# A change to a kernel

A Trainium2 kernel in raw Bass. Each change is traced through the code before it is run; then its result is given, and at the end why.

## The inputs

From the reference program:

~~~python
kernel_name = 'mk_lm_tower_d1_tok_ids256_r4_cce5fc'
~~~

The reference program's inputs, by name, type and shape:

~~~text
x: int32 [128, 128]
L0_tok_emb_table: float32 [129, 64]
L0_tok_W_in: float32 [64, 64]
L0_tok_b_oah: float32 [64]
L0_attn_w_qkv: float32 [768, 64]
L0_attn_w_out: float32 [64, 256]
L0_attn_b_out: float32 [64]
L0_ffn_gamma: float32 [64]
L0_ffn_beta: float32 [64]
L0_ffn_Wr: float32 [64, 8]
L0_ffn_br: float32 [8]
L0_ffn_W1: float32 [8, 64, 128]
L0_ffn_b1: float32 [8, 128]
L0_ffn_W2: float32 [8, 128, 64]
L0_ffn_b2: float32 [8, 64]
~~~

## The kernel

This version passes the check below. Parts that the changes do not touch are left out, as marked.

~~~python
from contextlib import ExitStack
import concourse.bass as bass
from concourse import mybir
F32 = mybir.dt.float32
F32R = mybir.dt.float32r
BF16 = mybir.dt.bfloat16
I32 = mybir.dt.int32
ALU = mybir.AluOpType
ACT = mybir.ActivationFunctionType
AX = mybir.AxisListType
B, T, C = 128, 128, 64
HEADS, DH = 4, 64
E, H = 8, 128
GB = 4
NG = B // GB
GT = GB * T
VROWS = T + 1
ROW = 3 * C // 2 + C
SCALE = DH ** -0.5
EPS_LN = 1e-5
EPS_NRM = 1e-12
BIG = 3.0e38
def live(unit, count=NG):
    return not isinstance(unit, int) or 0 <= unit < count
def ge(eng, sem, value):
    if not isinstance(value, int) or value > 0:
        eng.wait_ge(sem, value)
def build_program(nc, x, emb_ext, w_in_t, b_oah, w_qkv, w_out_t, b_out, gamma, beta, w_r, b_r,
                  w1, b1_t, w2, b2, out):
    with ExitStack() as ctx:
        def sb(name, shape, dt=F32):
            return ctx.enter_context(nc.sbuf_tensor(name, shape, dt))
        def ps(name):
            return ctx.enter_context(nc.psum_tensor(name, [128, 512], F32))
        def sem(name):
            return ctx.enter_context(nc.semaphore(name))
        def ring(name, shape, dt=F32, n=2):
            return [sb(f"{name}{i}", shape, dt) for i in range(n)]
        ident = sb("ident", [128, 128])
# ... lines 40 to 42 left out
        minus_half = sb("minus_half", [128, GB])
# ... lines 44 to 46 left out
        maskT = sb("maskT", [T, B])
        start_f = sb("start_f", [1, B])
        start_i = sb("start_i", [1, B], I32)
        emb_f = sb("emb_f", [128, 2, C])
        emb_rest = sb("emb_rest", [128, 2, C])
        emb_tab = sb("emb_tab", [128, 2, ROW])
        emb0 = sb("emb0", [1, C])
        emb0_sq = sb("emb0_sq", [1, C])
        nrm0 = sb("nrm0", [C, B])
        w_in_sb = sb("w_in_sb", [C, C])
        b_oah_bc = sb("b_oah_bc", [128, C])
        b_out_bc = sb("b_out_bc", [128, C])
        qkv = sb("qkv", [DH, 3 * HEADS, 2, C])
        wo = sb("wo", [DH, HEADS, C])
        m_hi = sb("m_hi", [128, HEADS * C], F32R)
        m_lo = sb("m_lo", [128, HEADS * C], F32R)
# ... lines 63 to 65 left out
        w1_hi = sb("w1_hi", [128, E, H], F32R)
        w1_lo = sb("w1_lo", [128, E, H], F32R)
        b1_sb = sb("b1_sb", [H, E])
        w2_sb = sb("w2_sb", [H, E, C])
        b2_diag = sb("b2_diag", [GB * E, GB * C])
        wr_f = sb("wr_f", [128, E])
        wr_split = sb("wr_split", [128, 2, E], F32R)
        br_bc = sb("br_bc", [128, E])
        gamma2 = sb("gamma2", [128, 1])
        beta2 = sb("beta2", [128, 1])
        descend = sb("descend", [128, GB, E])
        resid = sb("resid", [T, B, C])
        ids = ring("ids", [128, GT], I32)
        pe_rows = ring("pe_rows", [T, GB, ROW])
        rel = ring("rel", [T, GB, T], BF16)
        n2 = ring("n2", [C, GB])
        n2g = ring("n2g", [C, GB])
        rn = ring("rn", [C, GB])
        p1s = ring("p1s", [C, GT])
        cnt = ring("cnt", [T, GB])
        rcnt = ring("rcnt", [T, GB])
        h0 = ring("h0", [T, GB, C])
        hcur = ring("hcur", [T, GB, C])
        hsum = ring("hsum", [T, GB])
        nmean = ring("nmean", [T, GB])
# ... lines 91 to 95 left out
        xn = ring("xn", [T, GB, 2, C])
# ... lines 97 to 108 left out
        xs2 = ring("xs2", [128, GT], F32R)
# ... lines 110 to 128 left out
        hT = ring("hT", [H, E, GT])
# ... lines 130 to 133 left out
        table = nc.dram_tensor("table", (256, ROW), F32, kind="Internal").ap()
        S = [ps("psS0"), ps("psS1")]
        PT = [ps("psT0"), ps("psT1")]
        O = [ps("psO0"), ps("psO1")]
        M = [ps("psM0"), ps("psM1")]
        s_ld_x, s_ld_emb, s_ld_att, s_ld_ffn = (sem(n) for n in ("ld_x", "ld_emb", "ld_att", "ld_ffn"))
        s_const, s_zero, s_one = sem("const"), sem("zero"), sem("one")
        s_causal = sem("causal_done")
        s_xflt, s_xT, s_keyT, s_len, s_start, s_startf = (sem(n) for n in ("xflt", "xTd", "keyT", "len", "start", "startf"))
        s_emb, s_table, s_e0, s_n0, s_nrm0 = (sem(n) for n in ("emb", "tabled", "e0", "n0", "nrm0d"))
        s_fold, s_split, s_w1 = sem("fold"), sem("split"), sem("w1split")
        s_b2z = sem("b2z")
        s_ids = [sem("ids_a"), sem("ids_b")]
        s_rows = [sem("rows_a"), sem("rows_b")]
        (s_rel, pe_n2, s_n2, s_n2g, s_rn, pe_p1, s_p1s, pe_o1, s_cnt, s_rcnt, s_h0, s_h, s_hsum, s_nmean,
         s_xc, s_sq, s_vsum, s_var, s_rstd, s_xn, s_base_h) = (
            sem(f"a_{n}") for n in ("rel", "pe_n2", "n2", "n2g", "rn", "pe_p1", "p1s", "pe_o1", "cnt", "rcnt", "h0",
                                    "h", "hsum", "nmean", "xc", "sq", "vsum", "var", "rstd", "xn", "base_h"))
# ... lines 152 to 155 left out
        (b_hsum, b_nmean, b_xc, b_sq, b_vsum, b_var, b_rstd, b_xn, bpe_d, b_xT, b_xhi, b_xs) = (
            sem(f"b_{n}") for n in ("hsum", "nmean", "xc", "sq", "vsum", "var", "rstd", "xn", "pe_d", "xT", "xhi", "xs"))
        (bpe_lg, b_lg, b_top, b_eq, b_rank, b_best, b_hot1, b_rest, b_top2, b_eq2, b_rank2, b_best2, b_hot2,
         b_gap, b_th, b_wfirst, b_hdif, b_hmul, b_w, bpe_wT, b_wT, bpe_yb, b_base) = (
            sem(f"b_{n}") for n in ("pe_lg", "lg", "top", "eq", "rank", "best", "hot1", "rest", "top2", "eq2", "rank2",
                                    "best2", "hot2", "gap", "th", "wfirst", "hdif", "hmul", "w", "pe_wT", "wT",
                                    "pe_yb", "base"))
        (bpe_l1, b_gelu, bpe_y, b_prod, b_moe, b_final) = (
            sem(f"b_{n}") for n in ("pe_l1", "gelu", "pe_y", "prod", "moe", "out"))
        s_heads2 = sem("a_heads2")
        b_whalf, b_lg_part = sem("b_whalf"), sem("b_lg_part")
        s_store = [sem("store_a"), sem("store_b")]
        block = ctx.enter_context(nc.Block())
        ids_flat = x.rearrange("b t -> (b t)")
        LOOP_A = (4, 30)
        STEPS_A = NG + 2
        LOOP_B = (4, 32)
        HALVES = (0, 64)
        FFN_LOADED = 16 * (11 + GB)
        STEPS_B = NG + 3
        def sweep(eng, step, loop, steps):
            for k in range(loop[0]):
                step(k, k % 2)
            with eng.Fori(loop[0] // 2, loop[1] // 2) as i:
                step(2 * i, 0)
                step(2 * i + 1, 1)
            for k in range(loop[1], steps):
                step(k, k % 2)
        @block.sync
        def _(sp):
            sp.dma_start(x_int[:], x).then_inc(s_ld_x, 16)
            sp.dma_start(emb_f[:], emb_ext.rearrange("(c p) n -> p c n", p=128)).then_inc(s_ld_emb, 16)
            sp.dma_start(emb0[:], emb_ext[T:T + 1, :]).then_inc(s_ld_emb, 16)
            for d in range(2):
                sp.dma_start(qkv[:, :, d, :], w_qkv.rearrange("(c e) d -> e c d", e=DH)).then_inc(s_ld_att, 16)
            sp.dma_start(wo[:], w_out_t.rearrange("(h e) o -> e h o", e=DH)).then_inc(s_ld_att, 16)
            sp.dma_start(w_in_sb[:], w_in_t).then_inc(s_ld_att, 16)
            sp.dma_start(b_oah_bc[:], b_oah.partition_broadcast(128)).then_inc(s_ld_att, 16)
            sp.dma_start(b_out_bc[:], b_out.partition_broadcast(128)).then_inc(s_ld_att, 16)
            sp.wait_ge(s_emb, 1)
            sp.dma_start(table.rearrange("(c p) n -> p c n", p=128), emb_tab[:]).then_inc(s_table, 16)
            sp.wait_ge(s_table, 16)
            sp.wait_ge(s_start, 1)
            def step(k, par):
                ge(sp, s_rel, k - 1)
                sp.dma_start(ids[par][:], ids_flat[bass.ds(k * GT, GT)].partition_broadcast(128)) \
                  .then_inc(s_ids[par], 16)
                ge(sp, pe_p1, k - 1)
                for b in range(GB):
                    first = sp.value_load(start_i[0:1, bass.ds(k * GB + b, 1)], min_val=0, max_val=T)
                    sp.dma_start(pe_rows[par][:, b, :], table[bass.ds(first, T), :]).then_inc(s_rows[par], 16)
            sweep(sp, step, (2, NG), NG)
            def store(k, par):
                ge(sp, b_final, k + 1)
                sp.dma_start(out[bass.ds(k * GB, GB)].rearrange("b t c -> t b c"), yout[par][:]) \
                  .then_inc(s_store[par], 16)
            sweep(sp, store, (2, NG), NG)
            for par in range(2):
                sp.wait_ge(s_store[par], 16 * NG // 2)
        @block.gpsimd
        def _(pool):
# ... lines 217 to 222 left out
            pool.affine_select(out=causal[:], in_=causal[:], compare_op=ALU.is_ge, fill=0.0, base=0,
                               pattern=[[-1, T]], channel_multiplier=1).then_inc(s_causal, 1)
            pool.memset(b2_diag[:], 0.0).then_inc(s_b2z, 1)
            pool.dma_start(w1_f[0:C], w1.rearrange("e d h -> d e h")).then_inc(s_ld_ffn, 16)
            pool.dma_start(w1_f[C:128], w1.rearrange("e d h -> d e h")).then_inc(s_ld_ffn, 16)
            pool.dma_start(b1_sb[:], b1_t).then_inc(s_ld_ffn, 16)
            pool.dma_start(w2_sb[:], w2.rearrange("e h c -> h e c")).then_inc(s_ld_ffn, 16)
            pool.dma_start(br_bc[:], b_r.partition_broadcast(128)).then_inc(s_ld_ffn, 16)
            for d in range(2):
                pool.dma_start(wr_f[d * C:d * C + C], w_r).then_inc(s_ld_ffn, 16)
                pool.dma_start(gamma2[d * C:d * C + C], gamma.unsqueeze(1)).then_inc(s_ld_ffn, 16)
                pool.dma_start(beta2[d * C:d * C + C], beta.unsqueeze(1)).then_inc(s_ld_ffn, 16)
            pool.wait_ge(s_b2z, 1)
            for b in range(GB):
                pool.dma_start(b2_diag[b * E:b * E + E, b * C:b * C + C], b2).then_inc(s_ld_ffn, 16)
            pool.wait_ge(s_split, 1)
            pool.wait_ge(s_ld_att, 96)
            def add_pair(m_attn, col, par):
                ge(pool, s_on, 2 * m_attn + 2)
                ge(pool, s_attn, m_attn - 1)
                pool.tensor_tensor(heads2[par][:], onorm[par][:, :, 0:2, :], onorm[par][:, :, 2:4, :], ALU.add) \
                    .then_inc(s_heads2, 1)
                pool.wait_ge(s_heads2, m_attn + 1)
                ge(pool, s_h1, m_attn - 1)
                pool.tensor_tensor(attn[par][:], heads2[par][:, :, 0, :], heads2[par][:, :, 1, :], ALU.add) \
                    .then_inc(s_attn, 1)
                pool.wait_ge(s_attn, m_attn + 1)
                dst = resid[:, bass.ds(col, 2), :]
                pool.tensor_tensor(dst, dst, attn[par][:], ALU.add).then_inc(s_h1, 1)
            def step(k, par):
                a = k - 2
                if live(k):
                    ge(pool, s_p1s, k - 1)
                    pool.wait_ge(s_n2g, k + 1)
                    pool.tensor_tensor(rn[par][:], n2g[par][:], minus_half[0:C, :], ALU.pow).then_inc(s_rn, 1)
                if live(a - 1):
                    ge(pool, s_base_h, a)
                    add_pair(2 * (a - 1), (a - 1) * GB, 0)
                if live(k):
                    pool.wait_ge(s_h0, k + 1)
                    ge(pool, s_hsum, k - 1)
                    ge(pool, s_base_h, k - 1)
                    pool.tensor_tensor(hcur[par][:], h0[par][:], b_oah_bc[:].unsqueeze(1).broadcast_to([T, GB, C]),
                                       ALU.add).then_inc(s_h, 1)
                    pool.wait_ge(s_h, k + 1)
                    pool.tensor_tensor(resid[:, bass.ds(k * GB, GB), :], hcur[par][:],
                                       b_out_bc[:].unsqueeze(1).broadcast_to([T, GB, C]), ALU.add).then_inc(s_base_h, 1)
                    pool.wait_ge(s_nmean, k + 1)
                    ge(pool, s_xn, k - 1)
                    pool.tensor_tensor(xc[par][:], hcur[par][:], nmean[par][:].unsqueeze(2).broadcast_to([T, GB, C]),
                                       ALU.add).then_inc(s_xc, 1)
                    ge(pool, s_vsum, k - 1)
                    pool.wait_ge(s_xc, k + 1)
                    pool.tensor_tensor(sq[par][:], xc[par][:], xc[par][:], ALU.mult).then_inc(s_sq, 1)
                if live(a - 1):
                    add_pair(2 * (a - 1) + 1, (a - 1) * GB + 2, 1)
                if live(k):
                    pool.wait_ge(s_var, k + 1)
                    pool.tensor_tensor(rstd[par][:], var[par][:], minus_half[:], ALU.pow).then_inc(s_rstd, 1)
            sweep(pool, step, LOOP_A, STEPS_A + 1)
            def expert_step(k, par):
                opp = 1 - par
                if live(k):
                    pool.wait_ge(b_nmean, k + 1)
                    ge(pool, b_xn, k - 1)
                    pool.tensor_tensor(xc[par][:], resid[:, bass.ds(k * GB, GB), :],
                                       nmean[par][:].unsqueeze(2).broadcast_to([T, GB, C]), ALU.add).then_inc(b_xc, 1)
                    ge(pool, b_vsum, k - 1)
                    pool.wait_ge(b_xc, k + 1)
                    pool.tensor_tensor(sq[par][:], xc[par][:], xc[par][:], ALU.mult).then_inc(b_sq, 1)
                if live(k - 2):
                    g = k - 2
                    pool.wait_ge(b_th, g + 1)
                    pool.tensor_tensor(whalf[par][:], th[par][:], half[:], ALU.mult).then_inc(b_whalf, 1)
                    pool.wait_ge(b_whalf, g + 1)
                    ge(pool, b_hmul, g - 1)
                    pool.tensor_tensor(wfirst[par][:], whalf[par][:], half[:], ALU.add).then_inc(b_wfirst, 1)
                    pool.wait_ge(b_hot2, g + 1)
                    pool.tensor_tensor(hdif[par][:], hot1[par][:], hot2[par][:], ALU.subtract).then_inc(b_hdif, 1)
                    pool.wait_ge(b_hdif, g + 1)
                    pool.wait_ge(b_wfirst, g + 1)
                    pool.tensor_tensor(hmul[par][:], hdif[par][:],
                                       wfirst[par][:].unsqueeze(2).broadcast_to([T, GB, E]), ALU.mult).then_inc(b_hmul, 1)
                    ge(pool, b_prod, 4 * (g - 1))
                    ge(pool, bpe_wT, g - 1)
                    pool.wait_ge(b_hmul, g + 1)
                    pool.tensor_tensor(wfull[par][:], hmul[par][:], hot2[par][:], ALU.add).then_inc(b_w, 1)
                if live(k):
                    pool.wait_ge(b_var, k + 1)
                    pool.tensor_tensor(rstd[par][:], var[par][:], minus_half[:], ALU.pow).then_inc(b_rstd, 1)
                if live(k - 3):
                    g = k - 3
                    pool.wait_ge(b_moe, 4 * (g + 1))
                    pool.wait_ge(b_base, g + 1)
                    ge(pool, s_store[opp], 8 * (g - opp))
                    pool.tensor_tensor(yout[opp][:], moe[opp][:], base[opp][:], ALU.add).then_inc(b_final, 1)
            pool.wait_ge(s_xn, NG)
            sweep(pool, expert_step, LOOP_B, STEPS_B)
        @block.tensor
        def _(pe):
            pe.wait_ge(s_const, 1)
            pe.wait_ge(s_xflt, 1)
            pe.transpose(M[0][:, 0:B], x_flt[:], ident[:]).then_inc(s_xT, 1)
            pe.wait_ge(s_keyT, 2)
            pe.matmul(M[1][0:1, 0:B], ones_col[:], maskT[:], start=True, stop=True).then_inc(s_len, 1)
            pe.wait_ge(s_startf, 1)
            pe.wait_ge(s_e0, 1)
            pe.matmul(O[0][0:C, 0:B], emb0_sq[:], start_f[:], start=True, stop=True).then_inc(s_n0, 1)
            pe.wait_ge(s_ld_att, 96)
            for h in range(HEADS):
                pe.matmul(S[0][:, h * C:h * C + C], qkv[:, h, :, :], qkv[:, HEADS + h, 0, :], start=True, stop=True)
            for h in range(HEADS):
                last = pe.matmul(S[1][:, h * C:h * C + C], qkv[:, 2 * HEADS + h, :, :], wo[:, h, :],
                                 start=True, stop=True)
            last.then_inc(s_fold, 1)
            pe.wait_ge(s_split, 1)
            pe.wait_ge(s_nrm0, 1)
            pe.wait_ge(s_keyT, 3)
            def dots(s, b, par, a):
                q = b % 2
                if b == 0:
                    ge(pe, s_z, a + 1)
                ge(pe, s_exp, s - 1)
                for p in range(2):
                    last = pe.matmul(S[q][:, 2 * p * T:2 * p * T + 2 * T], z[p][par][:, b * T:b * T + T],
                                     xdiag[par][:, b, :, :], start=True, stop=True)
                last.then_inc(pe_dots, 1)
            def turn(s, q):
                ge(pe, s_exp, s + 1)
                ge(pe, s_pt, s - 1)
                for h in range(HEADS):
                    last = pe.transpose(PT[q][:, h * T:h * T + T], prob[q][:, h, :], ident[:])
                last.then_inc(pe_t, 1)
            def weigh(s, b, par, g):
                q = b % 2
                if b == 0:
                    ge(pe, s_u01, g + 1)
                    ge(pe, s_u23, g + 1)
                ge(pe, s_pt, s + 1)
                ge(pe, s_on, s - 1)
                for h in range(HEADS):
                    for t in HALVES:
                        last = pe.matmul(O[q][t:t + 64, h * (C + 1):(h + 1) * (C + 1)], probT[q][:, h, t:t + 64],
                                         u[par][:, b, h, :], start=True, stop=True)
                last.then_inc(pe_v, 1)
            def step(k, par):
                a, opp = k - 2, 1 - par
                if live(a):
                    dots(4 * a, 0, par, a)
                if live(k):
                    rows = pe_rows[par][:].bitcast(BF16)
                    pe.wait_ge(s_rows[par], 32 * (k - par) + 64)
                    ge(pe, s_u01, k - 1)
                    for b in range(GB):
                        last = pe.matmul(M[1][0:C, b:b + 1], pe_rows[par][:, b, 3 * C // 2:ROW],
                                         maskT[:, bass.ds(k * GB + b, 1)], start=True, stop=True)
                    last.then_inc(pe_n2, 1)
                    pe.wait_ge(s_rel, k + 1)
                    ge(pe, s_u23, k - 1)
                    ge(pe, s_h0, k)
                    for b in range(GB):
                        for part in range(3):
                            last = pe.matmul(M[0][0:C, b * T:b * T + T], rows[:, b, part * C:part * C + C],
                                             rel[par][:, b, :], start=(part == 0), stop=(part == 2))
                    last.then_inc(pe_p1, 1)
                if live(a - 1):
                    turn(4 * a - 1, 1)
                    weigh(4 * a - 2, 2, opp, a - 1)
                if live(k - 1):
                    pe.wait_ge(s_xn, k)
                    ge(pe, s_n2, k + 1 if live(k) else 0)
                    for b in range(GB):
                        last = pe.transpose(M[1][:, b * T:b * T + T], xn[opp][:, b, :, :], ident[:])
                    last.then_inc(pe_d, 1)
                if live(a):
                    dots(4 * a + 1, 1, par, a)
                if live(a):
                    turn(4 * a, 0)
                if live(k):
                    pe.wait_ge(s_p1s, k + 1)
                    for b in range(GB):
                        pe.matmul(M[0][:, GB * C + b:GB * C + b + 1], rel[par][:, b, :], ones_bf[:], start=True, stop=True)
                    for b in range(GB):
                        for t in HALVES:
                            last = pe.matmul(M[0][t:t + 64, b * C:b * C + C], p1s[par][:, b * T + t:b * T + t + 64],
                                             w_in_sb[:], start=True, stop=True)
                    last.then_inc(pe_o1, 1)
                if live(a - 1):
                    weigh(4 * a - 1, 3, opp, a - 1)
                if live(a):
                    dots(4 * a + 2, 2, par, a)
                    turn(4 * a + 1, 1)
# ... lines 415 to 428 left out
                if live(k - 1):
                    pe.wait_ge(s_z, k)
                    for half, done in ((0, pe_u01), (1, pe_u23)):
                        bank = M[1 - half]
                        for b in range(2):
# ... lines 434 to 436 left out
                            last = pe.matmul(dst, xs[opp][:, tok:tok + T], n_lo[:], start=False, stop=True)
                        last.then_inc(done, 1)
                if live(a):
                    weigh(4 * a + 1, 1, par, a)
# ... lines 441 to 445 left out
            pe.wait_ge(s_u23, NG)
            pe.wait_ge(s_ld_ffn, FFN_LOADED)
            pe.wait_ge(s_w1, 2)
            L, Y, Dp, Lg, Wb = S, O, PT[0], PT[1], M[0]
            def expert_step(k, par):
                opp = 1 - par
                for e in range(E):
                    if live(k - 2):
                        g, n = k - 2, 8 * (k - 2) + e
                        if e == 0:
                            pe.wait_ge(b_xs, g + 1)
                        ge(pe, b_gelu, n - 1)
                        pe.matmul(L[e % 2][:], w1_hi[:, e, :], xs2[par][:], start=True, stop=False)
                        pe.matmul(L[e % 2][:], w1_lo[:, e, :], xs2[par][:], start=False, stop=True).then_inc(bpe_l1, 1)
                    if e == 1 and live(k - 1):
                        pe.wait_ge(b_xn, k)
                        ge(pe, b_xT, k - 1)
                        for b in range(GB):
                            last = pe.transpose(Dp[:, b * T:b * T + T], xn[opp][:, b, :, :], ident[:])
                        last.then_inc(bpe_d, 1)
                    if e == 5 and live(k - 1):
                        pe.wait_ge(b_xs, k)
                        ge(pe, b_lg, k - 1)
                        for b in range(GB):
                            last = pe.matmul(Lg[:, b * 2 * E:(b + 1) * 2 * E], xs2[opp][:, b * T:b * T + T], wr_split[:],
                                             start=True, stop=True)
                        last.then_inc(bpe_lg, 1)
                    if e == 5 and live(k - 2):
                        pe.wait_ge(b_w, k - 1)
                        ge(pe, b_base, k - 2)
                        pe.transpose(Wb[0:GB * E, 256:256 + T], wfull[par][:], ident[:]).then_inc(bpe_wT, 1)
                    if e == 7 and live(k - 2):
                        pe.wait_ge(b_wT, k - 1)
                        pe.matmul(Wb[:, 0:GB * C], wT[par][:], b2_diag[:], start=True, stop=True).then_inc(bpe_yb, 1)
                    if live(k - 3):
                        g, b = k - 3, e // 2
                        if e == 0:
                            pe.wait_ge(b_gelu, 8 * (g + 1))
                        if e % 2 == 0:
                            ge(pe, b_prod, 4 * g + b - 1)
                        for i in range(4 * (e % 2), 4 * (e % 2) + 4):
                            for t in HALVES:
                                last = pe.matmul(Y[b % 2][t:t + 64, i * C:i * C + C],
                                                 hT[opp][:, i, b * T + t:b * T + t + 64], w2_sb[:, i, :],
                                                 start=True, stop=True)
                        if e % 2:
                            last.then_inc(bpe_y, 1)
            sweep(pe, expert_step, LOOP_B, STEPS_B)
        @block.scalar
        def _(act):
            def exps(s, q):
                ge(act, s_nmax, s + 1)
                ge(act, pe_t, s - 1)
                for h in range(HEADS):
                    last = act.activation(prob[q][:, h, :], S[q][:, h * T:h * T + T], ACT.Exp, bias=nmax[q][:, h:h + 1])
                last.then_inc(s_exp, 1)
            def take_turned(s, q):
                ge(act, pe_t, s + 1)
                ge(act, pe_v, s - 1)
                act.copy(probT[q][:], PT[q][:].rearrange("p (h i) -> p h i", h=HEADS)).then_inc(s_pt, 1)
            act.wait_ge(s_split, 1)
            def step(k, par):
                a, opp = k - 2, 1 - par
                if live(a):
                    exps(4 * a, 0)
                if live(a - 1):
                    take_turned(4 * a - 1, 1)
                if live(k - 1):
                    act.wait_ge(pe_d, k)
                    ge(act, pe_dots, 4 * (k - 2))
                    ge(act, s_xs, k - 2)
                    src = M[1][:].rearrange("p (b t) -> p b t", b=GB)
                    act.copy(xdiag[opp][0:C, :, 0, :], src[0:C])
                    act.copy(xdiag[opp][C:128, :, 1, :], src[C:128]).then_inc(s_xdiag, 1)
                if live(a):
                    exps(4 * a + 1, 1)
                if live(a):
                    take_turned(4 * a, 0)
                if live(a):
                    exps(4 * a + 2, 0)
                if live(k - 1):
                    act.wait_ge(pe_z, k)
                    ge(act, pe_dots, 4 * (k - 2))
                    act.copy(z[0][opp][:], M[1][:])
                    act.copy(z[1][opp][:], M[0][:]).then_inc(s_z, 1)
                if live(a):
                    take_turned(4 * a + 1, 1)
                if live(a):
                    exps(4 * a + 3, 1)
                if live(k - 1):
                    act.wait_ge(pe_u01, k)
                    ge(act, pe_v, 4 * (k - 2))
                    act.copy(u[opp][:, 0:2, :, 0:C], M[1][:].rearrange("p (b h c) -> p b h c", b=2, h=HEADS)) \
                       .then_inc(s_u01, 1)
                    act.wait_ge(pe_u23, k)
                    act.copy(u[opp][:, 2:4, :, 0:C], M[0][:].rearrange("p (b h c) -> p b h c", b=2, h=HEADS)) \
                       .then_inc(s_u23, 1)
                if live(a):
                    take_turned(4 * a + 2, 0)
            sweep(act, step, LOOP_A, STEPS_A + 1)
            act.wait_ge(s_ld_ffn, FFN_LOADED)
            def expert_step(k, par):
                opp = 1 - par
                for e in range(E):
                    if live(k - 2):
                        g, n = k - 2, 8 * (k - 2) + e
                        act.wait_ge(bpe_l1, n + 1)
                        if e % 2 == 0:
                            ge(act, bpe_y, 4 * (g - 1))
                        act.activation(hT[par][:, e, :], L[e % 2][:], ACT.Gelu, bias=b1_sb[:, e:e + 1]).then_inc(b_gelu, 1)
                    if e == 2 and live(k - 1):
                        act.wait_ge(bpe_d, k)
                        ge(act, b_xs, k - 2)
                        act.activation(xT[opp][:], Dp[:], ACT.Identity, scale=gamma2[:], bias=beta2[:]).then_inc(b_xT, 1)
                    if e == 3 and live(k - 2):
                        g = k - 2
                        act.wait_ge(b_gap, g + 1)
                        ge(act, b_wfirst, g - 1)
                        act.activation(th[par][:], gap[par][:], ACT.Tanh, scale=0.5).then_inc(b_th, 1)
                    if e == 6 and live(k - 2):
                        act.wait_ge(bpe_wT, k - 1)
                        ge(act, bpe_yb, k - 3)
                        act.copy(wT[par][:], Wb[0:GB * E, 256:256 + T]).then_inc(b_wT, 1)
            L, Dp, Wb = S, PT[0], M[0]
            sweep(act, expert_step, LOOP_B, STEPS_B)
        @block.vector
        def _(dve):
            dve.memset(ones_col[:], 1.0)
            dve.memset(ones_bf[:], 1.0)
            dve.memset(minus_half[:], -0.5)
            dve.memset(half[:], 0.5)
            dve.memset(emb_tab[:], 0.0)
            for r in range(2):
                dve.memset(xdiag[r][:], 0.0)
                dve.memset(u[r][:, :, :, C:C + 1], 1.0)
            for w in (m_lo, n_lo):
                dve.memset(w[C:128].bitcast(F32), 0.0)
# ... lines 583 to 588 left out
            dve.wait_ge(s_xT, 1)
            dve.tensor_scalar(maskT[:], M[0][:, 0:B], 0.0, None, ALU.not_equal).then_inc(s_keyT, 1)
            dve.tensor_scalar(key[:], M[0][:, 0:B], 0.0, -0.5, ALU.is_equal, ALU.mult).then_inc(s_keyT, 1)
            dve.wait_ge(s_keyT, 2)
# ... lines 593 to 598 left out
            dve.wait_ge(s_ld_emb, 32)
            dve.tensor_tensor(emb0_sq[:], emb0[:], emb0[:], ALU.mult).then_inc(s_e0, 1)
            parts = emb_tab[:].bitcast(BF16)
            dve.tensor_copy(parts[:, :, 0:C], emb_f[:]).then_inc(chain, 1)
# ... lines 603 to 606 left out
            dve.tensor_copy(parts[:, :, C:2 * C], emb_rest[:]).then_inc(chain, 1)
            dve.wait_ge(chain, 3)
            dve.tensor_tensor(emb_rest[:], emb_rest[:], parts[:, :, C:2 * C], ALU.subtract).then_inc(chain, 1)
            dve.wait_ge(chain, 4)
            dve.tensor_copy(parts[:, :, 2 * C:3 * C], emb_rest[:]).then_inc(s_emb, 1)
            dve.wait_ge(s_n0, 1)
            dve.tensor_copy(nrm0[:], O[0][0:C, 0:B]).then_inc(s_nrm0, 1)
            dve.wait_ge(s_fold, 1)
            dve.tensor_scalar(m_hi[:], S[0][:, 0:HEADS * C], SCALE, None, ALU.mult)
            dve.tensor_copy(n_hi[:], S[1][:, 0:HEADS * C]).then_inc(chain, 1)
            dve.wait_ge(chain, 5)
            dve.scalar_tensor_tensor(m_lo[0:C], S[0][0:C, 0:HEADS * C], SCALE, m_hi[0:C].bitcast(F32), ALU.mult, ALU.subtract)
            dve.tensor_tensor(n_lo[0:C], S[1][0:C, 0:HEADS * C], n_hi[0:C].bitcast(F32), ALU.subtract).then_inc(s_split, 1)
            def relation(k, par):
                dve.wait_ge(s_ids[par], 8 * (k - par) + 16)
                ge(dve, pe_o1, k - 1)
                for b in range(GB):
                    last = dve.scalar_tensor_tensor(rel[par][:, b, :], ids[par][:, b * T:b * T + T],
                                                    key[:, bass.ds(k * GB + b, 1)], causal[:], ALU.is_equal, ALU.mult)
                last.then_inc(s_rel, 1)
            def maxima(s, q):
                ge(dve, pe_dots, s + 1)
                ge(dve, s_exp, s - 1)
                dve.tensor_reduce(nmax[q][:], S[q][:].rearrange("p (h j) -> p h j", h=HEADS), AX.X, ALU.max,
                                  negate=True).then_inc(s_nmax, 1)
            def combine(s, b, freed):
                q, m, half = b % 2, b // 2, b % 2
                ge(dve, pe_v, s + 1)
                src = O[q][:, 0:HEADS * (C + 1)].rearrange("p (h c) -> p h c", h=HEADS)
                ge(dve, s_on, s - 1)
                if half == 0:
                    ge(dve, s_heads2, freed)
                dve.reciprocal(rden[q][:], src[:, :, C]).then_inc(s_rden, 1)
                ge(dve, s_rden, s + 1)
                dve.tensor_tensor(onorm[m][:, half], src[:, :, 0:C], rden[q][:].unsqueeze(2).broadcast_to([T, HEADS, C]),
                                  ALU.mult).then_inc(s_on, 1)
            dve.wait_ge(s_causal, 1)
            dve.wait_ge(s_keyT, 3)
            relation(0, 0)
            def step(k, par):
                a, opp = k - 2, 1 - par
                if live(a):
                    maxima(4 * a, 0)
                if live(k):
                    dve.wait_ge(pe_n2, k + 1)
                    dve.tensor_tensor(n2[par][:], M[1][0:C, 0:GB], nrm0[:, bass.ds(k * GB, GB)], ALU.add).then_inc(s_n2, 1)
                    ge(dve, s_rn, k - 1)
                    dve.wait_ge(s_n2, k + 1)
                    dve.tensor_scalar(n2g[par][:], n2[par][:], EPS_NRM ** 2, None, ALU.max).then_inc(s_n2g, 1)
                if live(k + 1):
                    relation(k + 1, opp)
                if live(a - 1):
                    combine(4 * a - 2, 2, 2 * a - 2)
                if live(k):
                    dve.wait_ge(pe_p1, k + 1)
                    dve.wait_ge(s_rn, k + 1)
                    ge(dve, pe_o1, k - 1)
                    dve.tensor_tensor(p1s[par][:].rearrange("p (b t) -> p b t", b=GB),
                                      M[0][0:C, :].rearrange("p (b t) -> p b t", b=GB),
                                      rn[par][:].unsqueeze(2).broadcast_to([C, GB, T]), ALU.mult).then_inc(s_p1s, 1)
                if live(a):
                    maxima(4 * a + 1, 1)
                if live(k - 1):
                    dve.wait_ge(s_xdiag, k)
                    ge(dve, pe_u23, k - 2)
                    xs_v = xs[opp][:].rearrange("p (b t) -> p b t", b=GB)
# ... lines 673 to 728 left out
            def bcast(t, n):
                return t[:].unsqueeze(2).broadcast_to([T, GB, n])
            def route_logits(g, r):
                dve.wait_ge(bpe_lg, g + 1)
                ge(dve, b_lg, g)
                parts = Lg[:, 0:2 * GB * E].rearrange("p (b w e) -> p b w e", b=GB, w=2)
                dve.tensor_tensor(lg_part[:], parts[:, :, 1, :], br_bc[:].unsqueeze(1).broadcast_to([T, GB, E]), ALU.add) \
                   .then_inc(b_lg_part, 1)
            def route_logits_sum(g, r):
                ge(dve, b_rest, g - 1)
                dve.wait_ge(b_lg_part, g + 1)
                parts = Lg[:, 0:2 * GB * E].rearrange("p (b w e) -> p b w e", b=GB, w=2)
                dve.tensor_tensor(lg[r][:], lg_part[:], parts[:, :, 0, :], ALU.add).then_inc(b_lg, 1)
            def route_top(g, r):
                ge(dve, b_gap, g - 1)
                dve.wait_ge(b_lg, g + 1)
                dve.tensor_reduce(top[r][:], lg[r][:], AX.X, ALU.max).then_inc(b_top, 1)
            def route_equal(g, r):
                ge(dve, b_rank2, g - 1)
                dve.wait_ge(b_top, g + 1)
                dve.tensor_tensor(eq[r][:], lg[r][:], bcast(top[r], E), ALU.is_equal).then_inc(b_eq, 1)
            def route_rank(g, r):
                ge(dve, b_hot2, g - 1)
                dve.wait_ge(b_eq, g + 1)
                dve.tensor_tensor(rank[r][:], eq[r][:], descend[:], ALU.mult).then_inc(b_rank, 1)
            def route_best(g, r):
                dve.wait_ge(b_rank, g + 1)
                dve.tensor_reduce(best[r][:], rank[r][:], AX.X, ALU.max).then_inc(b_best, 1)
            def route_hot(g, r):
                ge(dve, b_hdif, g - 1)
                dve.wait_ge(b_best, g + 1)
                dve.tensor_tensor(hot1[r][:], rank[r][:], bcast(best[r], E), ALU.is_equal).then_inc(b_hot1, 1)
            def route_rest(g, r):
                ge(dve, b_eq2, g - 1)
                dve.wait_ge(b_hot1, g + 1)
                dve.scalar_tensor_tensor(rest[r][:], hot1[r][:], -BIG, lg[r][:], ALU.mult, ALU.add).then_inc(b_rest, 1)
            def route_top2(g, r):
                dve.wait_ge(b_rest, g + 1)
                dve.tensor_reduce(top2[r][:], rest[r][:], AX.X, ALU.max).then_inc(b_top2, 1)
            def route_equal2(g, r):
                dve.wait_ge(b_top2, g + 1)
                dve.tensor_tensor(eq[r][:], rest[r][:], bcast(top2[r], E), ALU.is_equal).then_inc(b_eq2, 1)
                ge(dve, b_th, g - 1)
                dve.tensor_tensor(gap[r][:], top[r][:], top2[r][:], ALU.subtract).then_inc(b_gap, 1)
            def route_rank2(g, r):
                dve.wait_ge(b_eq2, g + 1)
                dve.tensor_tensor(rank[r][:], eq[r][:], descend[:], ALU.mult).then_inc(b_rank2, 1)
            def route_best2(g, r):
                dve.wait_ge(b_rank2, g + 1)
                dve.tensor_reduce(best[r][:], rank[r][:], AX.X, ALU.max).then_inc(b_best2, 1)
            def route_hot2(g, r):
                ge(dve, b_w, g - 1)
                dve.wait_ge(b_best2, g + 1)
                dve.tensor_tensor(hot2[r][:], rank[r][:], bcast(best[r], E), ALU.is_equal).then_inc(b_hot2, 1)
            def mix(g, b, r):
                s, q = 4 * g + b, b % 2
                dve.wait_ge(bpe_y, s + 1)
                dve.wait_ge(b_w, g + 1)
                ge(dve, b_moe, s - 1)
                dve.tensor_tensor(prod[q][:], Y[q][:].rearrange("p (e c) -> p e c", e=E),
                                  wfull[r][:, b, :].unsqueeze(2).broadcast_to([T, E, C]), ALU.mult).then_inc(b_prod, 1)
            def mix_sum(g, b, r):
                s, q = 4 * g + b, b % 2
                if b == 0:
                    ge(dve, b_final, g - 1)
                dve.wait_ge(b_prod, s + 1)
                dve.tensor_reduce(moe[r][:, b, :], prod[q][:].rearrange("p e c -> p c e"), AX.X, ALU.add) \
                   .then_inc(b_moe, 1)
# ... lines 797 to 877 left out
def kernel(x, L0_tok_emb_table, L0_tok_W_in, L0_tok_b_oah, L0_attn_w_qkv, L0_attn_w_out, L0_attn_b_out,
# ... lines 879 to 892 left out
    args = [nc.dram_tensor(name, a.shape, mybir.dt.from_np(a.dtype), kind="ExternalInput").ap()
            for name, a in arrays.items()]
    out = nc.dram_tensor("out", (B, T, C), F32, kind="ExternalOutput").ap()
# ... lines 896 to 899 left out
~~~

## The check

Each version is built for the chip and then run in the instruction-level simulator with its race detector on. The run must end, and the outputs must be finite and agree with the reference within bounds. A version can fail by a data race, a semaphore race, a deadlock, NaN or inf, wrong values, a read of memory that it has not written, or a refusal by the build. The simulator fills memory that was never written with NaN and refuses most reads of bytes that still belong to an earlier tile. The race detector takes semaphore waits and drains, with what follows from them, as order. Queue order serves between TensorE's matmuls and transposes, except in the row-tile case below; on another engine it does not order a compute instruction's write after an earlier compute instruction's read, whatever the distance. It also counts as data races, when nothing orders them, two engines on one PSUM bank and 32-partition quadrant, reads included; two matmuls from different row tiles of one tiling mode into one bank and quadrant; and two Pool instructions in which different Q7 cores both read or both write the same 16 partitions, the cores being counted from each operand's start partition. A wait on an engine's compute instruction covers its earlier compute instructions. Most reads of SBUF or PSUM bytes last written under another tensor's name are refused, padding included.

## Change 1, to the kernel above

~~~diff
--- before.py
+++ after.py
@@ -52,8 +52,8 @@
         emb_tab = sb("emb_tab", [128, 2, ROW])
         emb0 = sb("emb0", [1, C])
         emb0_sq = sb("emb0_sq", [1, C])
-        nrm0 = sb("nrm0", [C, B])
-        w_in_sb = sb("w_in_sb", [C, C])
+        nrm0 = sb("nrm0", [128, B // 2])
+        w_in_diag = sb("w_in_diag", [128, 2, C])
         b_oah_bc = sb("b_oah_bc", [128, C])
         b_out_bc = sb("b_out_bc", [128, C])
         qkv = sb("qkv", [DH, 3 * HEADS, 2, C])
@@ -78,10 +78,11 @@
         ids = ring("ids", [128, GT], I32)
         pe_rows = ring("pe_rows", [T, GB, ROW])
         rel = ring("rel", [T, GB, T], BF16)
-        n2 = ring("n2", [C, GB])
-        n2g = ring("n2g", [C, GB])
-        rn = ring("rn", [C, GB])
-        p1s = ring("p1s", [C, GT])
+        maskg = ring("maskg", [T, GB])
+        n2 = ring("n2", [128, GB // 2])
+        n2g = ring("n2g", [128, GB // 2])
+        rn = ring("rn", [128, GB // 2])
+        p1s = ring("p1s", [128, GB // 2 * T])
         cnt = ring("cnt", [T, GB])
         rcnt = ring("rcnt", [T, GB])
         h0 = ring("h0", [T, GB, C])
@@ -142,7 +143,7 @@
         s_xflt, s_xT, s_keyT, s_len, s_start, s_startf = (sem(n) for n in ("xflt", "xTd", "keyT", "len", "start", "startf"))
         s_emb, s_table, s_e0, s_n0, s_nrm0 = (sem(n) for n in ("emb", "tabled", "e0", "n0", "nrm0d"))
         s_fold, s_split, s_w1 = sem("fold"), sem("split"), sem("w1split")
-        s_b2z = sem("b2z")
+        s_b2z, s_w_in_zero = sem("b2z"), sem("w_in_zero")
         s_ids = [sem("ids_a"), sem("ids_b")]
         s_rows = [sem("rows_a"), sem("rows_b")]
         (s_rel, pe_n2, s_n2, s_n2g, s_rn, pe_p1, s_p1s, pe_o1, s_cnt, s_rcnt, s_h0, s_h, s_hsum, s_nmean,
@@ -162,7 +163,7 @@
                                     "pe_yb", "base"))
         (bpe_l1, b_gelu, bpe_y, b_prod, b_moe, b_final) = (
             sem(f"b_{n}") for n in ("pe_l1", "gelu", "pe_y", "prod", "moe", "out"))
-        s_heads2 = sem("a_heads2")
+        s_heads2, s_maskg = sem("a_heads2"), sem("a_maskg")
         b_whalf, b_lg_part = sem("b_whalf"), sem("b_lg_part")
         s_store = [sem("store_a"), sem("store_b")]
         block = ctx.enter_context(nc.Block())
@@ -189,7 +190,9 @@
             for d in range(2):
                 sp.dma_start(qkv[:, :, d, :], w_qkv.rearrange("(c e) d -> e c d", e=DH)).then_inc(s_ld_att, 16)
             sp.dma_start(wo[:], w_out_t.rearrange("(h e) o -> e h o", e=DH)).then_inc(s_ld_att, 16)
-            sp.dma_start(w_in_sb[:], w_in_t).then_inc(s_ld_att, 16)
+            sp.wait_ge(s_w_in_zero, 1)
+            for d in range(2):
+                sp.dma_start(w_in_diag[d * C:d * C + C, d], w_in_t).then_inc(s_ld_att, 16)
             sp.dma_start(b_oah_bc[:], b_oah.partition_broadcast(128)).then_inc(s_ld_att, 16)
             sp.dma_start(b_out_bc[:], b_out.partition_broadcast(128)).then_inc(s_ld_att, 16)
             sp.wait_ge(s_emb, 1)
@@ -236,7 +239,7 @@
             for b in range(GB):
                 pool.dma_start(b2_diag[b * E:b * E + E, b * C:b * C + C], b2).then_inc(s_ld_ffn, 16)
             pool.wait_ge(s_split, 1)
-            pool.wait_ge(s_ld_att, 96)
+            pool.wait_ge(s_ld_att, 112)
             def add_pair(m_attn, col, par):
                 ge(pool, s_on, 2 * m_attn + 2)
                 ge(pool, s_attn, m_attn - 1)
@@ -249,12 +252,19 @@
                 pool.wait_ge(s_attn, m_attn + 1)
                 dst = resid[:, bass.ds(col, 2), :]
                 pool.tensor_tensor(dst, dst, attn[par][:], ALU.add).then_inc(s_h1, 1)
+            def mask_columns(k, par):
+                ge(pool, pe_n2, k - 1)
+                pool.tensor_copy(maskg[par][:], maskT[:, bass.ds(k * GB, GB)]).then_inc(s_maskg, 1)
+            pool.wait_ge(s_keyT, 1)
+            mask_columns(0, 0)
             def step(k, par):
                 a = k - 2
                 if live(k):
                     ge(pool, s_p1s, k - 1)
                     pool.wait_ge(s_n2g, k + 1)
-                    pool.tensor_tensor(rn[par][:], n2g[par][:], minus_half[0:C, :], ALU.pow).then_inc(s_rn, 1)
+                    pool.tensor_tensor(rn[par][:], n2g[par][:], minus_half[:, 0:GB // 2], ALU.pow).then_inc(s_rn, 1)
+                if live(k + 1):
+                    mask_columns(k + 1, 1 - par)
                 if live(a - 1):
                     ge(pool, s_base_h, a)
                     add_pair(2 * (a - 1), (a - 1) * GB, 0)
@@ -327,8 +337,11 @@
             pe.matmul(M[1][0:1, 0:B], ones_col[:], maskT[:], start=True, stop=True).then_inc(s_len, 1)
             pe.wait_ge(s_startf, 1)
             pe.wait_ge(s_e0, 1)
-            pe.matmul(O[0][0:C, 0:B], emb0_sq[:], start_f[:], start=True, stop=True).then_inc(s_n0, 1)
-            pe.wait_ge(s_ld_att, 96)
+            starts = start_f[:].rearrange("o (m d) -> o d m", d=2)
+            for d in range(2):
+                last = pe.matmul(O[0][d * C:d * C + C, 0:B // 2], emb0_sq[:], starts[:, d], start=True, stop=True)
+            last.then_inc(s_n0, 1)
+            pe.wait_ge(s_ld_att, 112)
             for h in range(HEADS):
                 pe.matmul(S[0][:, h * C:h * C + C], qkv[:, h, :, :], qkv[:, HEADS + h, 0, :], start=True, stop=True)
             for h in range(HEADS):
@@ -372,17 +385,20 @@
                 if live(k):
                     rows = pe_rows[par][:].bitcast(BF16)
                     pe.wait_ge(s_rows[par], 32 * (k - par) + 64)
+                    pe.wait_ge(s_maskg, k + 1)
                     ge(pe, s_u01, k - 1)
                     for b in range(GB):
-                        last = pe.matmul(M[1][0:C, b:b + 1], pe_rows[par][:, b, 3 * C // 2:ROW],
-                                         maskT[:, bass.ds(k * GB + b, 1)], start=True, stop=True)
+                        d = b % 2 * C
+                        last = pe.matmul(M[1][d:d + C, b // 2:b // 2 + 1], pe_rows[par][:, b, 3 * C // 2:ROW],
+                                         maskg[par][:, b:b + 1], start=True, stop=True)
                     last.then_inc(pe_n2, 1)
                     pe.wait_ge(s_rel, k + 1)
                     ge(pe, s_u23, k - 1)
                     ge(pe, s_h0, k)
                     for b in range(GB):
+                        d, m = b % 2 * C, b // 2
                         for part in range(3):
-                            last = pe.matmul(M[0][0:C, b * T:b * T + T], rows[:, b, part * C:part * C + C],
+                            last = pe.matmul(M[0][d:d + C, m * T:m * T + T], rows[:, b, part * C:part * C + C],
                                              rel[par][:, b, :], start=(part == 0), stop=(part == 2))
                     last.then_inc(pe_p1, 1)
                 if live(a - 1):
@@ -402,10 +418,9 @@
                     pe.wait_ge(s_p1s, k + 1)
                     for b in range(GB):
                         pe.matmul(M[0][:, GB * C + b:GB * C + b + 1], rel[par][:, b, :], ones_bf[:], start=True, stop=True)
-                    for b in range(GB):
-                        for t in HALVES:
-                            last = pe.matmul(M[0][t:t + 64, b * C:b * C + C], p1s[par][:, b * T + t:b * T + t + 64],
-                                             w_in_sb[:], start=True, stop=True)
+                    for m in range(GB // 2):
+                        last = pe.matmul(M[0][:, m * 2 * C:(m + 1) * 2 * C], p1s[par][:, m * T:m * T + T], w_in_diag[:],
+                                         start=True, stop=True)
                     last.then_inc(pe_o1, 1)
                 if live(a - 1):
                     weigh(4 * a - 1, 3, opp, a - 1)
@@ -449,47 +464,46 @@
             L, Y, Dp, Lg, Wb = S, O, PT[0], PT[1], M[0]
             def expert_step(k, par):
                 opp = 1 - par
-                for e in range(E):
-                    if live(k - 2):
-                        g, n = k - 2, 8 * (k - 2) + e
-                        if e == 0:
-                            pe.wait_ge(b_xs, g + 1)
-                        ge(pe, b_gelu, n - 1)
-                        pe.matmul(L[e % 2][:], w1_hi[:, e, :], xs2[par][:], start=True, stop=False)
-                        pe.matmul(L[e % 2][:], w1_lo[:, e, :], xs2[par][:], start=False, stop=True).then_inc(bpe_l1, 1)
-                    if e == 1 and live(k - 1):
+                for b in range(GB):
+                    for e in (2 * b, 2 * b + 1):
+                        if live(k - 2):
+                            g, n = k - 2, 8 * (k - 2) + e
+                            if e == 0:
+                                pe.wait_ge(b_xs, g + 1)
+                            ge(pe, b_gelu, n - 1)
+                            pe.matmul(L[e % 2][:], w1_hi[:, e, :], xs2[par][:], start=True, stop=False)
+                            pe.matmul(L[e % 2][:], w1_lo[:, e, :], xs2[par][:], start=False, stop=True).then_inc(bpe_l1, 1)
+                    if b == 1 and live(k - 1):
                         pe.wait_ge(b_xn, k)
                         ge(pe, b_xT, k - 1)
-                        for b in range(GB):
-                            last = pe.transpose(Dp[:, b * T:b * T + T], xn[opp][:, b, :, :], ident[:])
+                        for i in range(GB):
+                            last = pe.transpose(Dp[:, i * T:i * T + T], xn[opp][:, i, :, :], ident[:])
                         last.then_inc(bpe_d, 1)
-                    if e == 5 and live(k - 1):
+                    if live(k - 3):
+                        g = k - 3
+                        if b == 0:
+                            pe.wait_ge(b_gelu, 8 * (g + 1))
+                        ge(pe, b_prod, 4 * g + b - 1)
+                        for e in range(E):
+                            for t in HALVES:
+                                last = pe.matmul(Y[b % 2][t:t + 64, e * C:e * C + C],
+                                                 hT[opp][:, e, b * T + t:b * T + t + 64], w2_sb[:, e, :],
+                                                 start=True, stop=True)
+                        last.then_inc(bpe_y, 1)
+                    if b == 2 and live(k - 1):
                         pe.wait_ge(b_xs, k)
                         ge(pe, b_lg, k - 1)
-                        for b in range(GB):
-                            last = pe.matmul(Lg[:, b * 2 * E:(b + 1) * 2 * E], xs2[opp][:, b * T:b * T + T], wr_split[:],
+                        for i in range(GB):
+                            last = pe.matmul(Lg[:, i * 2 * E:(i + 1) * 2 * E], xs2[opp][:, i * T:i * T + T], wr_split[:],
                                              start=True, stop=True)
                         last.then_inc(bpe_lg, 1)
-                    if e == 5 and live(k - 2):
+                    if b == 2 and live(k - 2):
                         pe.wait_ge(b_w, k - 1)
                         ge(pe, b_base, k - 2)
                         pe.transpose(Wb[0:GB * E, 256:256 + T], wfull[par][:], ident[:]).then_inc(bpe_wT, 1)
-                    if e == 7 and live(k - 2):
+                    if b == 3 and live(k - 2):
                         pe.wait_ge(b_wT, k - 1)
                         pe.matmul(Wb[:, 0:GB * C], wT[par][:], b2_diag[:], start=True, stop=True).then_inc(bpe_yb, 1)
-                    if live(k - 3):
-                        g, b = k - 3, e // 2
-                        if e == 0:
-                            pe.wait_ge(b_gelu, 8 * (g + 1))
-                        if e % 2 == 0:
-                            ge(pe, b_prod, 4 * g + b - 1)
-                        for i in range(4 * (e % 2), 4 * (e % 2) + 4):
-                            for t in HALVES:
-                                last = pe.matmul(Y[b % 2][t:t + 64, i * C:i * C + C],
-                                                 hT[opp][:, i, b * T + t:b * T + t + 64], w2_sb[:, i, :],
-                                                 start=True, stop=True)
-                        if e % 2:
-                            last.then_inc(bpe_y, 1)
             sweep(pe, expert_step, LOOP_B, STEPS_B)
         @block.scalar
         def _(act):
@@ -573,6 +587,7 @@
             dve.memset(ones_col[:], 1.0)
             dve.memset(ones_bf[:], 1.0)
             dve.memset(minus_half[:], -0.5)
+            dve.memset(w_in_diag[:], 0.0).then_inc(s_w_in_zero, 1)
             dve.memset(half[:], 0.5)
             dve.memset(emb_tab[:], 0.0)
             for r in range(2):
@@ -610,7 +625,7 @@
             dve.wait_ge(chain, 4)
             dve.tensor_copy(parts[:, :, 2 * C:3 * C], emb_rest[:]).then_inc(s_emb, 1)
             dve.wait_ge(s_n0, 1)
-            dve.tensor_copy(nrm0[:], O[0][0:C, 0:B]).then_inc(s_nrm0, 1)
+            dve.tensor_copy(nrm0[:], O[0][:, 0:B // 2]).then_inc(s_nrm0, 1)
             dve.wait_ge(s_fold, 1)
             dve.tensor_scalar(m_hi[:], S[0][:, 0:HEADS * C], SCALE, None, ALU.mult)
             dve.tensor_copy(n_hi[:], S[1][:, 0:HEADS * C]).then_inc(chain, 1)
@@ -649,7 +664,7 @@
                     maxima(4 * a, 0)
                 if live(k):
                     dve.wait_ge(pe_n2, k + 1)
-                    dve.tensor_tensor(n2[par][:], M[1][0:C, 0:GB], nrm0[:, bass.ds(k * GB, GB)], ALU.add).then_inc(s_n2, 1)
+                    dve.tensor_tensor(n2[par][:], M[1][:, 0:GB // 2], nrm0[:, bass.ds(k * (GB // 2), GB // 2)], ALU.add).then_inc(s_n2, 1)
                     ge(dve, s_rn, k - 1)
                     dve.wait_ge(s_n2, k + 1)
                     dve.tensor_scalar(n2g[par][:], n2[par][:], EPS_NRM ** 2, None, ALU.max).then_inc(s_n2g, 1)
@@ -661,9 +676,9 @@
                     dve.wait_ge(pe_p1, k + 1)
                     dve.wait_ge(s_rn, k + 1)
                     ge(dve, pe_o1, k - 1)
-                    dve.tensor_tensor(p1s[par][:].rearrange("p (b t) -> p b t", b=GB),
-                                      M[0][0:C, :].rearrange("p (b t) -> p b t", b=GB),
-                                      rn[par][:].unsqueeze(2).broadcast_to([C, GB, T]), ALU.mult).then_inc(s_p1s, 1)
+                    dve.tensor_tensor(p1s[par][:].rearrange("p (m t) -> p m t", m=GB // 2),
+                                      M[0][:, 0:GB // 2 * T].rearrange("p (m t) -> p m t", m=GB // 2),
+                                      rn[par][:].unsqueeze(2).broadcast_to([128, GB // 2, T]), ALU.mult).then_inc(s_p1s, 1)
                 if live(a):
                     maxima(4 * a + 1, 1)
                 if live(k - 1):
~~~

### Trace

1. Hunks in order.
- SBUF: `nrm0` [128, 64]; `w_in_sb` becomes `w_in_diag` [128, 2, 64]; new ring `maskg` [128, 4]; `n2`, `n2g`, `rn` [128, 2]; `p1s` [128, 256].
- New semaphores `s_w_in_zero`, `s_maskg`.
- SP: waits `s_w_in_zero`, two DMAs into `w_in_diag`, each +16 on `s_ld_att`.
- Pool: `s_ld_att` 112; new `mask_columns`; `pow` over 128 partitions.
- PE prologue: two matmuls into `O[0]` halves; `s_ld_att` 112.
- PE step: waits `s_maskg`; n2 into `M[1]` and p1 into `M[0]` on both partition halves; o1 as two matmuls.
- PE `expert_step`: reordered around `b`.
- DVE: memset of `w_in_diag`; new shapes for `nrm0`, `n2`, `p1s`.

2. Does 112 match `s_ld_att`? Old: 2 qkv + wo + w_in + 2 biases = 6 × 16 = 96. New: 7 × 16 = 112, the full count, at both printed waits. The Trainium skill, "DMA: Bandwidth & Descriptors", warns that with several DMAs on one semaphore only the full count means all data landed; 112 is that count.

3. Who writes `w_in_diag` first? `dve.memset(w_in_diag[:], 0.0).then_inc(s_w_in_zero, 1)` has no wait before it. SP waits for it, then writes [0:64, 0] and [64:128, 1], disjoint blocks. PE reads after `s_ld_att` 112 and `s_split`, a later DVE instruction, which covers the zeros. Its DVE neighbours are memsets of other tensors.

4. `maskg`, read after write. `mask_columns(0, 0)` gives `s_maskg` = 1; Pool step k writes group k+1 into slot `1 - par` and gives k+2. PE step 0 waits 1 (slot 0), step 1 waits 2 (slot 1), step 17 waits 18 (slot 1, columns 68:72), step 31 waits 32, written in Pool step 30 from columns 124:128. Step 31 has `live(32)` false. In the loop k+1 reaches 30, in bounds.

5. `maskg`, write after read. Group 2 overwrites slot 0, read by PE's n2 of group 0: `ge(pool, pe_n2, k - 1)` is `pe_n2` ≥ 1, set by the last of those matmuls. Group 31 waits 30, covering group 29. That line orders the reuse.

6. Can `pool.wait_ge(s_keyT, 1)` be met by the wrong increment? The first increment is DVE's `maskT` write. Pool has already passed `s_split`, which DVE raises after both printed `s_keyT` increments, so `maskT` is covered whichever is counted. The third increment is in lines left out.

7. Does `s_maskg` close a cycle? PE step k needs the copy in Pool step k-1. It directly follows `rn` of group k-1, which PE step k-1 already needs through `s_p1s`. Its only wait, `pe_n2` ≥ k-1, is implied by `s_n2g` ≥ k just before. Nothing of PE step k is required.

8. Pool cores. `rn`, `n2g`, `minus_half[:, 0:2]`, `maskg` and `maskT` all start at partition 0, so each core keeps its own 16 partitions in every instruction. All operands are SBUF. `minus_half` is set before `s_split`.

9. Norm layout. `starts[:, d]` holds batches 2m+d, so `nrm0[d*64+c, m]` belongs to batch 2m+d. Batch 4k+b has d = b%2, m = 2k + b//2. The n2 matmul writes `M[1][d:d + C, b // 2]`, and DVE adds `nrm0[:, ds(2k, 2)]`: k=0 columns 0:2, k=31 columns 62:64. All of `O[0][:, 0:64]` and `M[1][:, 0:2]` is written before it is read.

10. p1 accumulation. b=0: partitions 0:64, columns 0:128; b=1: 64:128, 0:128; b=2 and b=3: columns 128:256. Can a `start=True` break an open group? The Trainium skill, "PSUM — Partial Sum Buffer", says the first matmul clears written-bits, not data, over its bank and quadrants, and that two groups open together there clash. Each group's three parts finish before the next starts. DVE reads columns 0:256, all written, scaled by `rn[(d,c), m]`, the matching batch.

11. o1 values. Stationary `p1s[:, m*T:m*T+T]` is [128, 128], moving is [128, 2×64], output [128, 128] at column 128m. Column 128m + 64d + c sums only rows of half d, because the other block is zero. That column equals b×C + c for b = 2m+d, the old layout, and the counts stay at 256:260. Zero times finite `p1s` adds nothing.

12. Row tiles. n2, p1, count and o1 matmuls all contract over partitions 0:128; the two prologue matmuls both contract over partition 0. Only the output start, 0 or 64, differs, which makes column tiles on disjoint partitions.

13. New use of quadrants 2 and 3.
- `M[1]` n2 write against ACT's whole-bank `u` copy: `ge(pe, s_u01, k - 1)`; step k-1's copy gives k-1.
- DVE's n2 read against the transposes: `ge(pe, s_n2, k + 1 ...)`; ACT's `xdiag` copy follows `pe_d`.
- `M[0]` p1 write: `s_u23` ≥ k-1 and `s_h0` ≥ k.
- DVE's `p1s` read against PE's next `M[0]` write: `pe.wait_ge(s_p1s, k + 1)`; the z matmuls, left out, come later in PE's queue, and ACT follows `pe_z`.
- `O[0]`: `pe.wait_ge(s_nrm0, 1)` precedes `weigh`.
- `p1s` reuse: `ge(dve, pe_o1, k - 1)`, with `pe_o1` still on the last matmul.

14. Expert reorder, waits. Every old wait reappears: `b_xs`, `b_gelu` n-1, `b_xn`, `b_xT`, `b_gelu` 8(g+1), `b_prod` 4g+b-1, `b_lg`, `b_w`, `b_base`, `b_wT`. `bpe_y` still gains four per group, after all 16 matmuls of `Y[b % 2]`: g=0, b=2 waits `b_prod` ≥ 1; g=31, b=3 waits 126. Increments per step are unchanged.

15. Expert reorder, cycles. New order: L0 L1 Y0, L2 L3 Dp Y1, L4 L5 Y2 Lg WbT, L6 L7 Y3 Wb. Which increment now sits behind a wait it was not behind before? Only `bpe_d`, now behind L2 and L3, which need gelu 0 and 1 (k=5: `b_gelu` ≥ 25, 26). ACT runs gelu 0, 1, 2 before `act.wait_ge(bpe_d, k)`; they need `bpe_l1` up to L2 and `bpe_y` ≥ 4(k-3), from the previous step. L5 needs gelu 3, which follows xT, and Dp is issued before L5. ACT waits for `bpe_wT` after gelu 6; WbT precedes L6. Y0, Y2 and Y3 signal ahead of the Dp, Lg and Wb waits, earlier than before. DVE's `expert_step` is left out; the one new dependency involves PE and ACT only. At k=1 Dp runs alone; at k=34 only Y runs.

16. Space. `nrm0` −256 B, `w_in_diag` +256 B, `p1s` −2048 B, `maskg` +32 B per partition: a net decrease. PSUM is unchanged. Two semaphores are added to about 95 printed plus those in omitted lines, against the 256 on the core, of which some are reserved (the Trainium skill, "Trainium Architecture — The Big Picture").

17. Weighing. No printed line yields a race, cycle, unwritten read or wrong index. The riskiest new access is Pool's overwrite of `maskg` while PE may still read the slot, closed by `ge(pool, pe_n2, k - 1)`, with `pe.wait_ge(s_maskg, k + 1)` on the read side. Parts of `step`, `expert_step` and `kernel` are left out. The forecast is that this version passes.

Verdict before the run: it passes the check (chance of passing: 82 in 100).

### Result

The version passed the check.

## Why change 1 passed

A near version failed with a data race:

~~~text
PsumBankConflict: PSUM bank conflict (core 0): PE WRITE(psM0) and the earlier PE WRITE(psM0) both use PSUM bank 6, partitions 0-31, and nothing orders them: the earlier instruction is PE instruction #33 and engine PE is only synchronized with PE instructions through #28. PSUM collision: two Tensor Engine matmuls from different row tiles (stationary operands at SBUF partitions 0 and 64, tiling mode 64x64) write the same PSUM bank quadrant (partitions 0-63 and 0-63) without ordering. The PE array runs different row tiles of one tiling mode concurrently; on trn2 this is NRT error 1004 (PSUM_COLLISION) at 4 or more fp32 columns per matmul and silently wrong sums at 1-2 columns.
[cut]
~~~

From that version to this one:

~~~diff
--- before.py
+++ after.py
@@ -54,5 +54,5 @@
         emb0_sq = sb("emb0_sq", [1, C])
         nrm0 = sb("nrm0", [128, B // 2])
-        w_in2 = sb("w_in2", [128, C])
+        w_in_diag = sb("w_in_diag", [128, 2, C])
         b_oah_bc = sb("b_oah_bc", [128, C])
         b_out_bc = sb("b_out_bc", [128, C])
@@ -144,5 +144,5 @@
         s_emb, s_table, s_e0, s_n0, s_nrm0 = (sem(n) for n in ("emb", "tabled", "e0", "n0", "nrm0d"))
         s_fold, s_split, s_w1 = sem("fold"), sem("split"), sem("w1split")
-        s_b2z = sem("b2z")
+        s_b2z, s_w_in_zero = sem("b2z"), sem("w_in_zero")
         s_ids = [sem("ids_a"), sem("ids_b")]
         s_rows = [sem("rows_a"), sem("rows_b")]
@@ -191,6 +191,7 @@
                 sp.dma_start(qkv[:, :, d, :], w_qkv.rearrange("(c e) d -> e c d", e=DH)).then_inc(s_ld_att, 16)
             sp.dma_start(wo[:], w_out_t.rearrange("(h e) o -> e h o", e=DH)).then_inc(s_ld_att, 16)
+            sp.wait_ge(s_w_in_zero, 1)
             for d in range(2):
-                sp.dma_start(w_in2[d * C:d * C + C], w_in_t).then_inc(s_ld_att, 16)
+                sp.dma_start(w_in_diag[d * C:d * C + C, d], w_in_t).then_inc(s_ld_att, 16)
             sp.dma_start(b_oah_bc[:], b_oah.partition_broadcast(128)).then_inc(s_ld_att, 16)
             sp.dma_start(b_out_bc[:], b_out.partition_broadcast(128)).then_inc(s_ld_att, 16)
@@ -418,9 +419,7 @@
                     for b in range(GB):
                         pe.matmul(M[0][:, GB * C + b:GB * C + b + 1], rel[par][:, b, :], ones_bf[:], start=True, stop=True)
-                    for b in range(GB):
-                        d, m = b % 2 * C, b // 2
-                        for t in HALVES:
-                            last = pe.matmul(M[0][t:t + 64, b * C:b * C + C], p1s[par][d:d + C, m * T + t:m * T + t + 64],
-                                             w_in2[d:d + C], start=True, stop=True)
+                    for m in range(GB // 2):
+                        last = pe.matmul(M[0][:, m * 2 * C:(m + 1) * 2 * C], p1s[par][:, m * T:m * T + T], w_in_diag[:],
+                                         start=True, stop=True)
                     last.then_inc(pe_o1, 1)
                 if live(a - 1):
@@ -589,4 +588,5 @@
             dve.memset(ones_bf[:], 1.0)
             dve.memset(minus_half[:], -0.5)
+            dve.memset(w_in_diag[:], 0.0).then_inc(s_w_in_zero, 1)
             dve.memset(half[:], 0.5)
             dve.memset(emb_tab[:], 0.0)
~~~

The likeliest place to break was the o1 projection. Even batches of `p1s` now sit on partitions 0:64 and odd ones on 64:128.

The near version sliced them, `p1s[par][d:d + C, ...]` against `w_in2[d:d + C]`, with d alternating 0 and 64, into `M[0][t:t + 64, b * C:b * C + C]`. That gives two row tiles writing the same partitions of one bank. The message matches: stationary operands at partitions 0 and 64, mode 64x64, `psM0`, outputs on 0-63. It names #33 only by id; the pair is likely b=0 and b=1 at t=0.

The rule stands in the message: different row tiles of one tiling mode must not write one bank and quadrant unordered; it reports error 1004 from 4 fp32 columns, and these wrote 64.

The original kernel's similar loop kept `p1s` and `w_in_sb` on partitions 0:64, one row tile.

This version's `pe.matmul(M[0][:, m * 2 * C:(m + 1) * 2 * C], p1s[par][:, m * T:m * T + T], w_in_diag[:], ...)` contracts over all 128 partitions, so queue order serves. The zero blocks separate the batches, and `sp.wait_ge(s_w_in_zero, 1)` puts the memset before the two DMAs. No chip run is shown.

The trace in hindsight. The forecast was right. Steps 11 and 12 decided it: every changed matmul into `M[0]` and `M[1]` contracts over partitions 0:128, so no second row tile exists; step 3 ordered the zero fill. Step 17 named the `maskg` overwrite as riskiest, while the near run failed at the o1 matmuls, closed by step 12. One clause of step 15 is false: at k=1 Dp does not run alone, because the `Lg` matmuls under `if b == 2 and live(k - 1)` also run in that step. The forecast did not rest on it. Steps 6 (third `s_keyT` increment), 13 (z matmuls, the meaning of `s_h0`), 15 (DVE's `expert_step`) and 16 (omitted semaphores) rested on left-out lines; the pass settles them for the simulator: no race, no cycle, and the build accepted the kernel.

To carry over. When a change packs two items onto the partition halves of a matmul operand, list each matmul's operand start partition and output bank and quadrant: starts 0 and 64 in one tiling mode into the same bank and quadrant collide when nothing orders them. A full 128-partition contraction against a block-diagonal weight has one row tile, and a zero fill that covers the blocks must be ordered before the DMAs that load them.
